# A change to a kernel

A Trainium2 kernel in Tile. Each change is traced through the code before it is run; then its result is given, and at the end why.

## The inputs

From the reference program:

~~~python
kernel_name = 'mk_decoder_postln_d1_seqx_r4_1e8efe'
~~~

The reference program's inputs, by name, type and shape:

~~~text
x: float32 [16, 112, 1024]
ctx_4096: float32 [16, 375, 1024]
L0_attn_w_gate: float32 [2752, 1024]
L0_attn_w_up: float32 [2752, 1024]
L0_attn_w_down: float32 [1024, 2752]
L0_xattn_Wq: float32 [1024, 1024]
L0_xattn_Wk: float32 [1024, 256]
L0_xattn_Wv: float32 [1024, 256]
L0_xattn_Wo: float32 [1024, 1024]
L0_ffn_qweight: int32 [1024, 128]
L0_ffn_qscale: float32 [8, 1024]
L0_ffn_qzeros: int32 [8, 1024]
~~~

## The kernel

This version passes the check below.

~~~python
from collections import deque
from contextlib import ExitStack, contextmanager
import concourse.bass as bass
import concourse.tile as tile
from concourse import mybir
from concourse.bass import ds, ts
from concourse.masks import make_identity
from concourse._compat import with_exitstack
F32 = mybir.dt.float32
BF16 = mybir.dt.bfloat16
I32 = mybir.dt.int32
U16 = mybir.dt.uint16
U8 = mybir.dt.uint8
I8 = mybir.dt.int8
AF = mybir.ActivationFunctionType
ALU = mybir.AluOpType
AX = mybir.AxisListType
PSUM = bass.MemoryType.PSUM
DRAM = bass.MemoryType.DRAM
P = 128
B, S, D = 16, 112, 1024
NT = B * S
TT = NT // P
KC = D // P
FF = 2752
TOPK = FF // 2
SK = 375
KP, NKP = 125, 3
NH, NKV, HD = 32, 8, 32
REP = NH // NKV
KVD = NKV * HD
GB = 2
GT = GB * S
NG = 8
EPS = 1e-5
SCALE = HD ** (-0.5)
GATE_CHUNKS = [(0, 464), (464, 464), (928, 456), (1384, 456), (1840, 456), (2296, 456)]
FH = FF // 2
UP_CHUNKS = [(h * FH + o, w) for h in range(2) for o, w in ((0, 512), (512, 512), (1024, 352))]
HK = -(-FH // P)
FULL, REST = FH // P, FH % P
NV = 928
NA = FF - NV
EARLY = 3
UNPACK = 4
PIECES = 4
def layer_norm(nc, pool, y, out, negh):
    norm_apply(nc, y, out, *norm_stats(nc, pool, y, negh))
def norm_stats(nc, pool, y, negh):
    n = y.shape[0]
    st = pool.tile([P, 2, 6], F32, tag="ln_st", name="ln_st")
    mv = pool.tile([P, 2], F32, tag="ln_mv", name="ln_mv")
    rstd = pool.tile([P, 1], F32, tag="ln_rstd", name="ln_rstd")
    for i in range(2):
        nc.vector.bn_stats(st[:n, i, :], y[:, ts(i, D // 2)])
    nc.vector.bn_aggr(mv[:n], st[:n].rearrange("p a b -> p (a b)"))
    nc.vector.tensor_scalar(rstd[:n], mv[:n, 1:2], EPS, None, ALU.add)
    nc.gpsimd.tensor_tensor(rstd[:n], rstd[:n], negh[:n], ALU.pow)
    return mv[:n, 0:1], rstd[:n]
def norm_apply(nc, y, out, mean, rstd):
    nc.vector.tensor_scalar(out, y, mean, rstd, ALU.subtract, ALU.mult)
@contextmanager
def as_written(nc, tc):
    block = nc.cur_bb.bb
    first = len(block.instructions)
    yield
    last = {}
    for ins in block.instructions[first:]:
        if ins.engine in last:
            tc.add_manual_dep(
                ins, last[ins.engine].name,
                mybir.DependencyInfo(mybir.DependencyClass.NoSync, mybir.DependencyReason.DATA),
                reason="as written",
            )
        last[ins.engine] = ins
def gates_keys_up(
    nc, tc, ident, xT, wg, wu, ctxT, wk, wv, s_d, m_d, hT_d, k_d, v_d, down, left, ps_g, ps_t
):
    io_ctx, search_ctx, w_ctx = (ExitStack() for _ in range(3))
    io = io_ctx.enter_context(tc.tile_pool(name="g_io", bufs=2, side="right"))
    kvp = left.enter_context(tc.tile_pool(name="g_kv", bufs=1, side="left"))
    work = search_ctx.enter_context(tc.tile_pool(name="g_work", bufs=1, side="left"))
    rows = search_ctx.enter_context(tc.tile_pool(name="g_rows", bufs=3, side="left"))
    small = search_ctx.enter_context(tc.tile_pool(name="g_small", bufs=3, side="left"))
    wpool = w_ctx.enter_context(tc.tile_pool(name="g_w", bufs=1, side="right"))
    one = work.tile([P, 1], I32, tag="one", name="one")
    nc.vector.memset(one, 1)
    unit = work.tile([P, 1], BF16, tag="unit", name="unit")
    nc.vector.memset(unit, 1.0)
    wg_sb = wpool.tile([P, KC, FF], F32, tag="wg", name="wg_sb")
    wk_sb = kvp.tile([P, KC, KVD], F32, tag="wk", name="wk_sb")
    wv_sb = kvp.tile([P, KC, KVD], F32, tag="wv", name="wv_sb")
    xts, acts = {}, {}
    def load_x(t, why):
        xts[t] = io.tile([P, KC, P], F32, tag="xT", name=f"{why}xT_{t}")
        nc.sync.dma_start(xts[t], xT[t])
    def gate_chunk(t, c):
        off, w = GATE_CHUNKS[c]
        if c == 0 and t + 1 < TT:
            load_x(t + 1, "g")
        pg = ps_g.tile([P, 512], F32, tag="pg", name=f"pg_{t}_{c}")
        for kc in range(KC):
            nc.tensor.matmul(
                pg[:, :w], xts[t][:, kc, :], wg_sb[:, kc, ds(off, w)],
                start=(kc == 0), stop=(kc == KC - 1),
            )
        def evacuate():
            s = io.tile([P, 512], F32, tag="s", name=f"s_{t}_{c}", bufs=4)
            nc.scalar.activation(s[:, :w], pg[:, :w], AF.Sigmoid)
            nc.vector.tensor_mul(s[:, :w], s[:, :w], pg[:, :w])
            nc.gpsimd.dma_start(s_d[t][:, ds(off, w)], s[:, :w])
        return evacuate
    ctxs = {}
    def load_ctx(b):
        ctxs[b] = kvp.tile([P, KC, SK], F32, tag="ctx", name=f"ctx_{b}", bufs=2)
        nc.sync.dma_start(ctxs[b], ctxT[b])
    def kv_unit(b, u):
        if u == 0 and b + 1 < B:
            load_ctx(b + 1)
        if u == 2 and b % 2 and b // 2 < len(UP_CHUNKS):
            off, w = UP_CHUNKS[b // 2]
            nc.sync.dma_start(wu_sb[0][:, :, ds(off, w)], wu[:, :, ds(off, w)])
        c = ctxs[b]
        pk = ps_g.tile([P, 512], F32, tag="pg", name=f"pk_{b}_{u}")
        if u < 2:
            n, w, to = P, SK, k_d[b, :, u, :]
            for kc in range(KC):
                nc.tensor.matmul(
                    pk[:, :SK], wk_sb[:, kc, ts(u, P)], c[:, kc, :],
                    start=(kc == 0), stop=(kc == KC - 1),
                )
        else:
            n, w, to = KP, KVD, v_d[b, :, u - 2, :]
            for kc in range(KC):
                nc.tensor.matmul(
                    pk[:KP, :KVD], c[:, kc, ts(u - 2, KP)], wv_sb[:, kc, :],
                    start=(kc == 0), stop=(kc == KC - 1),
                )
        def evacuate():
            o = kvp.tile([P, SK], F32, tag="kv", name=f"kv_{b}_{u}", bufs=2)
            nc.scalar.copy(o[:n, :w], pk[:n, :w])
            nc.gpsimd.dma_start(to, o[:n, :w])
        return evacuate
    ups = [(t, c) for t in range(TT) for c in range(len(UP_CHUNKS))]
    sm, turned = {}, {}
    def load_up(n):
        if n >= len(ups):
            return
        t, c = ups[n]
        off, w = UP_CHUNKS[c]
        if c == 0:
            load_x(t, "u")
        s = io.tile([P, 512], F32, tag="s", name=f"us_{t}_{c}", bufs=4)
        m = io.tile([P, 512], BF16, tag="um", name=f"um_{t}_{c}", bufs=2)
        nc.sync.dma_start(s[:, :w], s_d[t][:, ds(off, w)])
        nc.sync.dma_start(m[:, :w], m_d[t][:, ds(off, w)])
        nc.gpsimd.tensor_tensor(s[:, :w], s[:, :w], m[:, :w], ALU.mult)
        sm[t, c] = s
    to_load = deque()
    def load_down():
        if to_load:
            to_load.popleft()()
    def up_chunk(n):
        t, c = ups[n]
        off, w = UP_CHUNKS[c]
        if n == 0:
            load_up(0)
            for tag, many, bufs in (("wk", 4, 1), ("wv", 4, 1), ("ctx", 6, 2), ("ctx", 6, 2)):
                to_load.extend(down.place(kvp, tag, many, bufs))
        load_up(n + 1)
        load_down()
        pu = ps_g.tile([P, 512], F32, tag="pg", name=f"pu_{t}_{c}")
        for kc in range(KC):
            nc.tensor.matmul(
                pu[:, :w], xts[t][:, kc, :], wu_sb[0][:, kc, ds(off, w)],
                start=(kc == 0), stop=(kc == KC - 1),
            )
        def evacuate():
            s = sm[t, c]
            nc.vector.tensor_mul(s[:, :w], s[:, :w], pu[:, :w])
        return evacuate
    def turn(n):
        t, c = ups[n]
        off, w = UP_CHUNKS[c]
        h = sm.pop((t, c))
        k0, nk = off // FH * HK + off % FH // P, -(-w // P)
        pt = ps_t.tile([P, 4, P], F32, tag="pt", name=f"pt_{t}_{c}")
        hT = io.tile([P, 4, P], F32, tag="hT", name=f"hT_{t}_{c}", bufs=2)
        for k in range(nk):
            r = min(P, w - k * P)
            nc.tensor.transpose(pt[:r, k, :], h[:, ds(k * P, r)], ident)
        whole = w // P
        nc.scalar.copy(hT[:, :whole, :], pt[:, :whole, :])
        nc.gpsimd.dma_start(hT_d[t][:, k0 : k0 + whole, :], hT[:, :whole, :])
        if nk > whole:
            r = w % P
            nc.scalar.copy(hT[:r, whole, :], pt[:r, whole, :])
            nc.gpsimd.dma_start(hT_d[t][:r, k0 + whole, :], hT[:r, whole, :])
    state = {}
    def load_row(t):
        acts[t] = rows.tile([P, FF], F32, tag="a", name=f"a_{t}")
        nc.sync.dma_start(acts[t], s_d[t])
    def start(t):
        nc.scalar.activation(acts[t], acts[t], AF.Abs)
        st = {k: small.tile([P, 1], F32, tag=k, name=f"{k}_{t}") for k in ("nlt", "sgn")}
        for k in ("cand", "next", "rej"):
            st[k] = small.tile([P, 1], I32, tag=k, name=f"{k}_{t}")
        nc.vector.memset(st["cand"].bitcast(F32), 2.0)
        state[t] = st
    def count(t, bit):
        st, a = state[t], acts[t]
        cand = st["cand"].bitcast(F32)
        jv = work.tile([P, NV], U8, tag="jv", name=f"jv_{t}")
        ja = work.tile([P, NA], I8, tag="ja", name=f"ja_{t}")
        nc.scalar.activation(
            ja, a[:, NV:], AF.Sign, bias=cand, scale=-1.0, accum_out=st["sgn"]
        )
        nc.vector.tensor_scalar(
            jv, a[:, :NV], cand, -(TOPK - 1 - NA / 2), ALU.is_lt, ALU.add, accum_out=st["nlt"]
        )
        nc.vector.tensor_scalar(st["next"], st["cand"], (1 << bit) >> 1, None, ALU.bitwise_xor)
    def update(t, bit):
        st = state[t]
        nc.vector.tensor_scalar(st["rej"], st["nlt"], -2.0, st["sgn"], ALU.mult, ALU.is_lt)
        nc.vector.tensor_scalar(
            st["cand"], st["rej"], bit, st["next"], ALU.logical_shift_left, ALU.bitwise_xor
        )
    def finish(t):
        st, a = state.pop(t), acts.pop(t)
        e = work.tile([P, FF], BF16, tag="e", name=f"e_{t}")
        c = work.tile([P, FF], U16, tag="c", name=f"c_{t}")
        m = work.tile([P, FF], BF16, tag="m", name=f"m_{t}")
        late = c.bitcast(BF16)
        for k in ("p", "over", "left"):
            st[k] = small.tile([P, 1], F32, tag=k, name=f"{k}_{t}")
        cand = st["cand"].bitcast(F32)
        n = FF // PIECES
        def value():
            nc.vector.tensor_copy(st["p"], cand)
            nc.vector.tensor_tensor(st["cand"], st["p"].bitcast(I32), one, ALU.add)
            nc.vector.tensor_scalar(m, a, cand, None, ALU.is_lt, ALU.add, accum_out=st["nlt"])
            nc.vector.tensor_scalar(
                st["sgn"], st["nlt"], float(TOPK - 1), cand, ALU.is_le, ALU.mult
            )
            nc.vector.tensor_scalar(st["over"], st["nlt"], float(TOPK - 1), None, ALU.is_gt)
            nc.vector.tensor_scalar(st["left"], st["nlt"], -1.0, float(TOPK), ALU.mult, ALU.add)
            nc.vector.tensor_max(st["p"], st["p"], st["sgn"])
        def equal():
            nc.vector.tensor_scalar(e, a, st["p"], None, ALU.is_equal)
        def above():
            nc.vector.tensor_scalar(m, a, st["p"], None, ALU.is_gt)
        def rank(i):
            at = ts(i, n)
            nc.vector.tensor_tensor_scan(
                c[:, at], unit.to_broadcast([P, n]), e[:, at],
                c[:, i * n - 1 : i * n] if i else 0.0, ALU.mult, ALU.add,
            )
        def behind_left():
            nc.vector.tensor_scalar(
                st["left"], c[:, FF - 1 :], st["over"], st["left"], ALU.mult, ALU.add
            )
            nc.vector.tensor_scalar(late, c, st["left"], None, ALU.is_gt)
        def mask(i):
            at = ts(i, n)
            nc.gpsimd.tensor_tensor(e[:, at], e[:, at], late[:, at], ALU.mult)
            nc.gpsimd.tensor_tensor(m[:, at], m[:, at], e[:, at], ALU.add)
            if i == PIECES - 1:
                nc.gpsimd.dma_start(m_d[t], m)
                found.add(t)
        pieces.extend([value, equal, above])
        pieces.extend(lambda i=i: rank(i) for i in range(PIECES))
        pieces.append(behind_left)
        pieces.extend(lambda i=i: mask(i) for i in range(PIECES))
    wu_sb = []
    def swap():
        w_ctx.close()
        wpool = w_ctx.enter_context(tc.tile_pool(name="u_w", bufs=1, side="right"))
        wu_sb.append(wpool.tile([P, KC, FF], F32, tag="wu", name="wu_sb"))
    stream = deque()
    for t in range(TT):
        for c in range(len(GATE_CHUNKS)):
            stream.append((GATE_CHUNKS[c][1], lambda t=t, c=c: gate_chunk(t, c)))
        if t == TT - 2:
            stream.append((0, lambda: load_ctx(0)))
    stream.append((0, swap))
    for b in range(B):
        for u in range(2 + NKP):
            stream.append((SK if u < 2 else KVD, lambda b=b, u=u: kv_unit(b, u)))
    for n, (t, c) in enumerate(ups):
        stream.append((UP_CHUNKS[c][1] * 1.07, lambda n=n: up_chunk(n)))
    found, pieces = set(), deque()
    behind, to_turn = deque(), deque()
    def blocked():
        t = next((t for t in range(TT) if t not in found), None)
        return 0 if t is None else len(UP_CHUNKS) * (TT - t) + 1
    def settle(keep):
        while len(behind) > keep:
            evacuate, n = behind.popleft()
            evacuate()
            if n is not None:
                to_turn.append(n)
    def emit():
        at = len(ups) - len(stream)
        w, what = stream.popleft()
        while len(to_turn) > 1:
            turn(to_turn.popleft())
        evacuate = what()
        if evacuate:
            behind.append((evacuate, at if at >= 0 else None))
            settle(1)
        return w
    load_x(0, "g")
    for off, w in GATE_CHUNKS:
        for k in ([ts(i, 2) for i in range(KC // 2)] if off == 0 else [slice(0, KC)]):
            nc.sync.dma_start(wg_sb[:, k, ds(off, w)], wg[:, k, ds(off, w)])
    nc.sync.dma_start(wk_sb, wk)
    nc.sync.dma_start(wv_sb, wv)
    for _ in range(2 * len(GATE_CHUNKS) + 1):
        emit()
    half = 16
    ends = len(UP_CHUNKS) + PIECES + 1
    share = sum(w for w, _ in list(stream)[:-ends]) / (2 * half * TT)
    load_row(0)
    due = 0.0
    def beside():
        nonlocal due
        due += share
        if pieces:
            pieces.popleft()()
        while due > 0 and len(stream) > blocked():
            due -= emit()
    for j in range(TT + 1):
        new, old = (j if j < TT else None), (j - 1 if j else None)
        if new is not None:
            start(new)
        for i in range(half):
            bit_n, bit_o = 30 - i, 30 - half - i
            if new is not None:
                count(new, bit_n)
            if old is not None and i:
                update(old, bit_o + 1)
            if new is not None:
                beside()
            if old is not None and bit_o >= 0:
                count(old, bit_o)
            if new is not None:
                update(new, bit_n)
            if old is not None:
                beside()
            if i == 3 * half // 4 and j + 1 < TT:
                load_row(j + 1)
        if old is not None:
            finish(old)
    while pieces:
        pieces.popleft()()
        if len(pieces) % 2 and len(stream) > blocked():
            emit()
    search_ctx.close()
    to_load.extend(down.settle(left))
    while stream:
        emit()
        load_down()
    down.first_blocks()
    settle(0)
    while to_turn:
        turn(to_turn.popleft())
    w_ctx.close()
    io_ctx.close()
class Down:
    def __init__(self, nc, tc, negh, wd, hT_d, x, x1_d, ps):
        self.nc, self.tc, self.negh, self.wd, self.hT_d = nc, tc, negh, wd, hT_d
        self.x, self.x1_d, self.ps = x, x1_d, ps
        self.pairs = TT // 2
        self.parts = {"11": [], "21": []}
        self.asked = [(b, k) for b in ("11", "21") for k in range(HK)]
        self.n_blocks = 0
        self.live = {}
    def place(self, pool, tag, n, bufs):
        tile = pool.tile([P, n, 512], F32, tag=tag, name=f"wd_{len(self.asked)}", bufs=bufs)
        steps = []
        for i in range(n):
            b, k = self.asked.pop(0)
            if i and self.parts[b]:
                k0, a = self.parts[b][-1]
                self.parts[b][-1] = (k0, tile[:, i - (k - k0) : i + 1, :])
            else:
                self.parts[b].append((k, tile[:, i : i + 1, :]))
            at = (0 if b == "11" else FH) + k * P
            r = P if k < FULL else REST
            steps.append(
                lambda to=tile[:r, i, :], at=at, r=r: self.nc.sync.dma_start(
                    to, self.wd[ds(at, r), :512]
                )
            )
        return steps
    def chunk(self, b, k):
        k0, tile = [p for p in self.parts[b] if p[0] <= k][-1]
        return tile[:, k - k0, :]
    def settle(self, left):
        self.left = left
        self.a1 = left.enter_context(self.tc.tile_pool(name="d_a", bufs=1, side="left"))
        return self.place(self.a1, "wd", len(self.asked), 1)
    def block(self, t, h):
        pool = (self.a1, self.a2)[self.n_blocks // 4 % 2] if self.a2 else self.a1
        self.n_blocks += 1
        a = pool.tile([P, HK, P], F32, tag="h", name=f"h_{self.n_blocks}", bufs=4)
        h_d = self.hT_d[t]
        self.nc.sync.dma_start(a[:, :FULL, :], h_d[:, ds(h * HK, FULL), :])
        self.nc.sync.dma_start(a[:REST, FULL, :], h_d[:REST, h * HK + FULL, :])
        return a
    def first_blocks(self):
        self.a2 = None
        n = self.pairs
        self.order = [(j, h) for s in range(n + 1) for j, h in ((s, 0), (s - 1, 1)) if 0 <= j < n]
        self.ahead = deque(self.block(2 * j, h) for j, h in self.order[:3])
    def product(self, bank, a, b):
        for k in range(HK):
            r = P if k < FULL else REST
            self.nc.tensor.matmul(
                bank, a[:r, k, :], b(k)[:r],
                start=(k == 0), stop=(k == HK - 1),
            )
    def combine(self, engine, out, a, b, op):
        engine.tensor_tensor(out[:, :FULL], a[:, :FULL], b[:, :FULL], op)
        engine.tensor_tensor(out[:REST, FULL], a[:REST, FULL], b[:REST, FULL], op)
    def combine_parts(self, b, out, x, y, op):
        for k0, tile in self.parts[b]:
            n = tile.shape[1]
            full = min(n, FULL - k0)
            if full:
                self.nc.vector.tensor_tensor(
                    out(k0, tile)[:, :full], x(k0, tile)[:, :full], y(k0, tile)[:, :full], op
                )
            if full < n:
                self.nc.vector.tensor_tensor(
                    out(k0, tile)[:REST, full], x(k0, tile)[:REST, full],
                    y(k0, tile)[:REST, full], op,
                )
    def bank(self, name):
        return self.ps.tile([P, 512], F32, tag="pg", name=name)
    def first_passes(self):
        nc, tc = self.nc, self.tc
        acc = self.left.enter_context(tc.tile_pool(name="d_acc", bufs=1, side="left"))
        with ExitStack() as ctx:
            self.a2 = ctx.enter_context(tc.tile_pool(name="d_a2", bufs=1, side="left"))
            w = ctx.enter_context(tc.tile_pool(name="d_w", bufs=1, side="right"))
            n = self.pairs
            b12, b22, t2 = (w.tile([P, HK, 512], F32, tag=k, name=k) for k in ("b12", "b22", "t2"))
            self.c11, self.u, self.v = (
                [acc.tile([P, 512], F32, tag=f"{k}{j}", name=f"{k}_{j}") for j in range(n)]
                for k in ("c11", "u", "v")
            )
            def load_chunk(to, i, k):
                r = P if k < FULL else REST
                nc.sync.dma_start(to[:r, k, :], self.wd[ds(i * FH + k * P, r), 512:])
            others = deque((to, i, k) for k in range(HK) for i, to in enumerate((b12, b22)))
            for s, (j, h) in enumerate(self.order):
                if s + 3 < len(self.order):
                    jj, hh = self.order[s + 3]
                    self.ahead.append(self.block(2 * jj, hh))
                for _ in range(min(3, len(others))):
                    load_chunk(*others.popleft())
                if s == 9:
                    self.combine(nc.vector, b12, b22, b12, ALU.subtract)
                    self.combine_parts(
                        "11", lambda k, t: t2[:, k : k + t.shape[1]],
                        lambda k, t: b12[:, k : k + t.shape[1]], lambda k, t: t, ALU.add,
                    )
                if s == len(self.order) - 3:
                    self.load_sums(0)
                a = self.ahead.popleft()
                p = self.bank(f"m{1 + h}_{j}")
                self.product(p, a, lambda k: self.chunk(("11", "21")[h], k))
                if h == 0:
                    nc.scalar.copy(self.u[j], p)
                else:
                    nc.vector.tensor_add(self.c11[j], self.u[j], p)
            self.combine_parts(
                "11", lambda k, t: t, lambda k, t: b22[:, k : k + t.shape[1]],
                lambda k, t: t2[:, k : k + t.shape[1]], ALU.subtract,
            )
            self.combine_parts(
                "21", lambda k, t: t, lambda k, t: t2[:, k : k + t.shape[1]],
                lambda k, t: t, ALU.subtract,
            )
            for j in range(n):
                if j + 1 < n:
                    self.load_sums(j + 1)
                else:
                    self.a2 = None
                    self.load_rest(0)
                s2, s3, s4 = self.live.pop(j)
                p, q, r = (self.bank(f"m{i}_{j}") for i in (6, 3, 7))
                self.product(p, s2, lambda k: t2[:, k, :])
                nc.vector.tensor_add(self.u[j], self.u[j], p)
                self.product(q, s4, lambda k: b22[:, k, :])
                nc.vector.tensor_add(self.v[j], self.u[j], q)
                self.product(r, s3, lambda k: b12[:, k, :])
                nc.vector.tensor_add(self.u[j], self.u[j], r)
    def load_sums(self, j):
        v = self.nc.vector
        a11, a12, a21, a22 = (self.block(2 * j + i, h) for i in range(2) for h in range(2))
        self.combine(v, a22, a21, a22, ALU.add)
        self.combine(v, a21, a11, a21, ALU.subtract)
        self.combine(v, a22, a22, a11, ALU.subtract)
        self.combine(v, a12, a12, a22, ALU.subtract)
        self.live[j] = a22, a21, a12
    def load_rest(self, j):
        a21, a22 = (self.block(2 * j + 1, h) for h in range(2))
        self.combine(self.nc.vector, a21, a21, a22, ALU.add)
        self.live[j] = a21, a22
    def last_pass(self, beside):
        nc = self.nc
        with ExitStack() as ctx:
            ld = ctx.enter_context(self.tc.tile_pool(name="d_ld", bufs=4, side="right"))
            small = ctx.enter_context(self.tc.tile_pool(name="d_small", bufs=2, side="right"))
            def load_rows(j):
                ys = [ld.tile([P, D], F32, tag="y", name=f"y_{j}_{i}") for i in range(2)]
                for i, y in enumerate(ys):
                    nc.sync.dma_start(y, self.x[ts(2 * j + i, P), :])
                return ys
            def add_rows(j, ys):
                for i, h, c in ((0, 0, self.c11), (0, 1, self.v), (1, 1, self.u), (1, 0, self.u)):
                    y = ys[i][:, ts(h, 512)]
                    nc.gpsimd.tensor_tensor(y, y, c[j], ALU.add)
            def norm(j, i, y):
                layer_norm(nc, small, y, y, self.negh)
                nc.gpsimd.dma_start(self.x1_d[ts(2 * j + i, P), :], y)
            rows = {0: load_rows(0)}
            add_rows(0, rows[0])
            for j in range(self.pairs):
                if j + 1 < self.pairs:
                    self.load_rest(j + 1)
                s1, a22 = self.live.pop(j)
                y0, y1 = rows.pop(j)
                p, q = self.bank(f"m5_{j}"), self.bank(f"m4_{j}")
                self.product(p, s1, lambda k: self.chunk("11", k))
                nc.vector.tensor_add(y0[:, 512:], y0[:, 512:], p)
                nc.vector.tensor_add(y1[:, 512:], y1[:, 512:], p)
                norm(j, 0, y0)
                if j + 1 < self.pairs:
                    rows[j + 1] = load_rows(j + 1)
                self.product(q, a22, lambda k: self.chunk("21", k))
                nc.vector.tensor_tensor(y1[:, :512], y1[:, :512], q, ALU.subtract)
                norm(j, 1, y1)
                if j + 1 < self.pairs:
                    add_rows(j + 1, rows[j + 1])
                for step in beside[j]:
                    step()
def unpack_steps(nc, pool, w_sb, qw, qs, qz):
    w, n = D // 8, P // NG
    loaded = {}
    def by_place(a):
        return a.unsqueeze(1).to_broadcast([P, UNPACK, w])
    def load(i):
        q = pool.tile([P, w], I32, tag="q", name=f"q_{i}")
        zi = pool.tile([P, w], I32, tag="zi", name=f"zi_{i}")
        sc = pool.tile([P, w], F32, tag="sc", name=f"sc_{i}")
        nc.scalar.dma_start(q, qw[:, ts(i, w)])
        for g in range(NG):
            nc.scalar.dma_start(zi[ts(g, n), :], qz[g : g + 1, ts(i, w)].to_broadcast([n, w]))
            nc.scalar.dma_start(sc[ts(g, n), :], qs[g : g + 1, ts(i, w)].to_broadcast([n, w]))
        loaded[i] = q, zi, sc
    def compute(i):
        q, zi, sc = loaded.pop(i)
        zf = pool.tile([P, w], F32, tag="zf", name=f"zf_{i}", bufs=1)
        nc.vector.tensor_copy(zf, zi)
        for j0 in range(0, 8, UNPACK):
            b = pool.tile([P, UNPACK, w], I32, tag="b", name=f"b_{i}_{j0}", bufs=1)
            f = b.bitcast(F32)
            for j in range(UNPACK):
                nc.vector.tensor_scalar(
                    b[:, j, :], q, 4 * (j0 + j), 15, ALU.logical_shift_right, ALU.bitwise_and
                )
            nc.vector.tensor_tensor(f, b, by_place(zf), ALU.subtract)
            nc.vector.tensor_tensor(
                w_sb[:, j0 : j0 + UNPACK, ts(i, w)], f, by_place(sc), ALU.mult
            )
    return [[lambda i=i, step=step: step(i) for i in range(8)] for step in (load, compute)]
class Queries:
    def __init__(self, nc, tc, ctx, ident, x1_d, wq_sb, ps):
        self.nc, self.ident, self.x1_d, self.wq_sb, self.ps = nc, ident, x1_d, wq_sb, ps
        self.pool = ctx.enter_context(tc.tile_pool(name="q_work", bufs=1, side="right"))
        self.x1T, self.qT, self.xr = {}, {}, {}
    def fetch(self, g, bb):
        self.xr[g, bb] = self.pool.tile([S, D], F32, tag="xr", name=f"xr_{g}_{bb}")
        self.nc.sync.dma_start(self.xr[g, bb], self.x1_d[ds((g * GB + bb) * S, S), :])
    def rows(self, g, bb):
        nc = self.nc
        if bb == 0:
            self.x1T[g] = self.pool.tile([P, KC, GT], F32, tag="x1T", name=f"x1T_{g}")
            self.qT[g] = self.pool.tile([P, KC, GT], F32, tag="qT", name=f"qT_{g}", bufs=2)
        xr = self.xr.pop((g, bb))
        for k0 in range(0, KC, 4):
            pt = self.ps.tile([P, 4, S], F32, tag="pg", name=f"xrT_{g}_{bb}_{k0}")
            for k in range(4):
                nc.tensor.transpose(pt[:, k, :], xr[:, ts(k0 + k, P)], self.ident[:S, :S])
            nc.scalar.copy(self.x1T[g][:, k0 : k0 + 4, ts(bb, S)], pt)
    def chunk(self, g, mc):
        nc = self.nc
        pq = self.ps.tile([P, 512], F32, tag="pg", name=f"pq_{g}_{mc}")
        for kc in range(KC):
            nc.tensor.matmul(
                pq[:, :GT], self.wq_sb[:, kc, ts(mc, P)], self.x1T[g][:, kc, :],
                start=(kc == 0), stop=(kc == KC - 1),
            )
        nc.vector.tensor_scalar(self.qT[g][:, mc, :], pq[:, :GT], SCALE, None, ALU.mult)
def attention_and_ffn(nc, tc, ident, ident_b, negh, x1_d, k_d, v_d, queries, wf_sb, wo, out):
    with ExitStack() as ctx:
        const = ctx.enter_context(tc.tile_pool(name="a_const", bufs=1))
        wo_sb = const.tile([P, KC, D], F32, tag="wo", name="wo_sb")
        ld = ctx.enter_context(tc.tile_pool(name="a_ld", bufs=2))
        work = ctx.enter_context(tc.tile_pool(name="a_work", bufs=2))
        small = ctx.enter_context(tc.tile_pool(name="a_small", bufs=3))
        ps = queries.ps = ctx.enter_context(tc.tile_pool(name="ps", bufs=3, space=PSUM))
        ps_s = ctx.enter_context(tc.tile_pool(name="ps_s", bufs=1, space=PSUM))
        ps_o = ctx.enter_context(tc.tile_pool(name="ps_o", bufs=1, space=PSUM))
        batch, aTs = {}, {}
        def load_batch(b):
            kt = ld.tile([P, 2, SK], F32, tag="kT", name=f"kT_{b}")
            vt = ld.tile([KP, NKP, KVD], F32, tag="v", name=f"v_{b}")
            nc.sync.dma_start(kt, k_d[b])
            nc.sync.dma_start(vt, v_d[b])
            batch[b] = (kt, vt)
        def scores(b, c, r):
            kt = batch[b][0]
            q = queries.qT[b // GB]
            pr = work.tile([S, 4, SK], F32, tag="pr", name=f"pr_{b}_{c}_{r}", bufs=3)
            nmax = small.tile([S, 4], F32, tag="nmax", name=f"nmax_{b}_{c}_{r}", bufs=2)
            sums = small.tile([S, 4], F32, tag="sums", name=f"sums_{b}_{c}_{r}", bufs=4)
            sc = ps_s.tile([S, 4, 512], F32, tag="sc", name=f"sc_{b}_{c}_{r}")
            for i in range(4):
                nc.tensor.matmul(
                    sc[:, i, :SK], q[ts(i, HD), c * REP + r, ds((b % GB) * S, S)],
                    kt[ts(i, HD), c, :], start=True, stop=True,
                )
            for h in range(2):
                nc.vector.tensor_reduce(
                    nmax[:, ts(h, 2)], sc[:, ts(h, 2), :SK], AX.X, ALU.max, negate=True
                )
            for i in range(4):
                nc.scalar.activation(
                    pr[:, i, :], sc[:, i, :SK], AF.Exp, bias=nmax[:, i : i + 1],
                    accum_out=sums[:, i : i + 1],
                )
            return pr, sums
        def normalize(b, c, r, pr, sums):
            nc.vector.reciprocal(sums, sums)
            nc.gpsimd.tensor_tensor(
                pr, pr, sums.unsqueeze(2).to_broadcast([S, 4, SK]), ALU.mult
            )
            return pr
        tps = {}
        def probs_t(b, c, r, pr):
            if r == 0:
                tps[b, c] = work.tile(
                    [KP, NKP, 4, REP, S], F32, tag="tp", name=f"tp_{b}_{c}"
                )
            tp = tps[b, c]
            for k in range(NKP):
                pt = ps.tile([P, 4, S], F32, tag="pg", name=f"pt_{b}_{c}_{r}_{k}")
                for i in range(4):
                    nc.tensor.transpose(pt[:KP, i, :], pr[:, i, ts(k, KP)], ident[:S, :S])
                if k == 1:
                    nc.scalar.copy(tp[:, k, :, r, :], pt[:KP])
                else:
                    nc.vector.tensor_copy(tp[:, k, :, r, :], pt[:KP])
        sums_o = {}
        def values(b, c, k):
            _, vt = batch[b]
            tp = tps[b, c]
            if k == 0:
                sums_o[b, c] = ps_o.tile([P, REP, S], F32, tag="po", name=f"po_{b}_{c}")
            o = sums_o[b, c]
            for i in range(4):
                nc.tensor.matmul(
                    o[ts(i, HD)], vt[:, k, ts(4 * c + i, HD)], tp[:, k, i],
                    start=(k == 0), stop=(k == NKP - 1),
                )
            if k < NKP - 1:
                return
            del tps[b, c], sums_o[b, c]
            at = b * S
            while at < (b + 1) * S:
                t = at // P
                n = min((t + 1) * P, (b + 1) * S) - at
                if t not in aTs:
                    aTs[t] = work.tile([P, 2, REP, P], F32, tag="aT", name=f"aT_{t}", bufs=3)
                nc.scalar.copy(aTs[t][:, c, :, ds(at % P, n)], o[:, :, ds(at - b * S, n)])
                at += n
        class Tail:
            def __init__(self, t):
                self.t = t
                self.xt = ld.tile([P, D], F32, tag="x1", name=f"x1_{t}", bufs=3)
                nc.sync.dma_start(self.xt, x1_d[ts(t, P), :])
            def project(self, i):
                aT = aTs[self.t]
                pp = ps.tile([P, 512], F32, tag="pg", name=f"pp_{self.t}_{i}")
                for h in range(2):
                    for r in range(REP):
                        nc.tensor.matmul(
                            pp[:, :256], aT[:, h, r, :], wo_sb[:, h * REP + r, ts(i, 256)],
                            start=(h == 0 and r == 0), stop=(h == 1 and r == REP - 1),
                        )
                x = self.xt[:, ts(i, 256)]
                nc.vector.tensor_add(x, x, pp[:, :256])
                if i == 3:
                    del aTs[self.t]
            def project_halves(self, h, pp):
                aT = aTs[self.t]
                for i in range(2):
                    for r in range(REP):
                        nc.tensor.matmul(
                            pp[:, i, :], aT[:, h, r, :], wo_sb[:, h * REP + r, ts(i, 512)],
                            start=(h == 0 and r == 0), stop=(h == 1 and r == REP - 1),
                        )
                    if h == 1:
                        x = self.xt[:, ts(i, 512)]
                        nc.vector.tensor_add(x, x, pp[:, i, :])
            def stats(self):
                self.norm = norm_stats(nc, small, self.xt, negh)
            def normed(self):
                norm_apply(nc, self.xt, self.xt, *self.norm)
                self.xb = work.tile([P, D], BF16, tag="xb", name=f"xb_{self.t}", bufs=1)
                nc.vector.tensor_copy(self.xb, self.xt)
            def turn(self):
                self.x2T = work.tile([P, 8, P], BF16, tag="x2T", name=f"x2T_{self.t}", bufs=1)
                pt = ps.tile([P, 8, P], BF16, tag="pg", name=f"px2_{self.t}")
                by_place = self.xb.rearrange("t (p j) -> t j p", j=8)
                for j in range(8):
                    nc.tensor.transpose(pt[:, j, :], by_place[:, j, :], ident_b)
                nc.scalar.copy(self.x2T, pt)
            def packed(self):
                for i in range(2):
                    pf = ps.tile([P, 512], F32, tag="pg", name=f"pf_{self.t}_{i}")
                    for j in range(8):
                        nc.tensor.matmul(
                            pf, self.x2T[:, j, :], wf_sb[:, j, ts(i, 512)],
                            start=(j == 0), stop=(j == 7),
                        )
                    yb = work.tile([P, 512], BF16, tag="yb", name=f"yb_{self.t}_{i}")
                    nc.vector.tensor_copy(yb, pf)
                    x = self.xt[:, ts(i, 512)]
                    nc.gpsimd.tensor_tensor(x, x, yb, ALU.add)
            def store(self):
                norm_apply(nc, self.xt, self.xt, *self.norm)
                nc.sync.dma_start(out[ts(self.t, P), :], self.xt)
        units = [(b, c, r) for b in range(B) for c in range(2) for r in range(REP)]
        n_units = len(units)
        per_group = n_units // (B // GB)
        load_batch(0)
        by_head = wo.rearrange("p (c i) n -> p i c n", i=4)
        by_rep = wo_sb.rearrange("p (c r) n -> p r c n", r=REP)
        for i in range(4):
            for r in range(REP):
                nc.sync.dma_start(by_rep[ts(i, HD), r], by_head[ts(r, HD), i])
        asked, behind, light = deque((0, mc) for mc in range(EARLY, KC)), deque(), {}
        turned, fetched = GB, GB
        prs, tails = {}, {}
        done = 0
        def at(n, step):
            light.setdefault(n, []).append(step)
        def piece(n):
            i = next((i for i, (first, *_) in enumerate(behind) if first <= n), None)
            if i is None:
                return False
            _, tail, part = behind[i]
            del behind[i]
            if part < 4:
                tail.project(part)
                if part == 3:
                    at(n + 1, tail.stats)
                    at(n + 2, tail.normed)
                    at(n + 3, tail.turn)
                    behind.appendleft((n + 4, tail, 4))
            else:
                tail.packed()
                at(n + 1, tail.stats)
                at(n + 2, tail.store)
            return True
        def lights(n):
            for step in light.pop(n, []):
                step()
        for n in range(n_units):
            b, c, r = units[n]
            if (c, r) == (1, 0) and b + 1 < B:
                load_batch(b + 1)
            prs[n] = scores(b, c, r)
            if n:
                prs[n - 1] = normalize(*units[n - 1], *prs[n - 1])
            due = asked and n >= asked[0][0] * per_group + asked[0][1] - 2
            if due or (not piece(n) and asked):
                queries.chunk(*asked.popleft())
            if n > 1:
                probs_t(*units[n - 2], prs.pop(n - 2))
            for k in range(NKP):
                m = n - 3 - k
                if m < 0 or units[m][2] < REP - 1:
                    continue
                b, c, _ = units[m]
                while k == NKP - 1 and ((b + 1) * S - 1) // P - 3 in aTs:
                    piece(n)
                while k == 0 and c == 1 and (done + len(tails) + 1) * P <= (b + 1) * S:
                    tails[done + len(tails)] = Tail(done + len(tails))
                values(b, c, k)
                while k == NKP - 1 and c == 1 and (done + 1) * P <= (b + 1) * S:
                    tail = tails.pop(done)
                    behind.extend((n + 1, tail, i) for i in range(4))
                    done += 1
            if not asked and turned < B:
                queries.rows(turned // GB, turned % GB)
                turned += 1
                if turned % GB == 0:
                    asked.extend((turned // GB - 1, mc) for mc in range(KC))
            if fetched == turned < B:
                queries.fetch(fetched // GB, fetched % GB)
                fetched += 1
            lights(n)
        n = n_units
        b = B - 1
        prs[n - 1] = normalize(*units[n - 1], *prs[n - 1])
        values(b, 0, NKP - 1)
        probs_t(*units[n - 2], prs.pop(n - 2))
        while piece(n):
            pass
        tail = Tail(TT - 1)
        pp = ps_s.tile([P, 4, 512], F32, tag="sc", name="pp_last")
        lights(n)
        tail.project_halves(0, pp)
        lights(n + 1)
        probs_t(*units[n - 1], prs.pop(n - 1))
        lights(n + 2)
        for k in range(NKP):
            values(b, 1, k)
        lights(n + 3)
        tail.project_halves(1, pp)
        tail.stats()
        tail.normed()
        n += 4
        while behind or light:
            piece(n)
            lights(n)
            n += 1
        tail.turn()
        tail.packed()
        tail.stats()
        tail.store()
@with_exitstack
def kernel_body(
    ctx: ExitStack,
    tc: tile.TileContext,
    x: bass.AP,
    xT: bass.AP,
    ctxT: bass.AP,
    wg: bass.AP,
    wu: bass.AP,
    wd: bass.AP,
    wq: bass.AP,
    wk: bass.AP,
    wv: bass.AP,
    wo: bass.AP,
    qw: bass.AP,
    qs: bass.AP,
    qz: bass.AP,
    out: bass.AP,
):
    nc = tc.nc
    const = ctx.enter_context(tc.tile_pool(name="const", bufs=1))
    dram = ctx.enter_context(tc.tile_pool(name="dram", bufs=1, space=DRAM))
    ident = const.tile([P, P], F32, tag="ident", name="ident")
    make_identity(nc, ident)
    ident_b = const.tile([P, P], BF16, tag="ident_b", name="ident_b")
    nc.vector.tensor_copy(ident_b, ident)
    negh = const.tile([P, 1], F32, tag="negh", name="negh")
    nc.gpsimd.memset(negh, -0.5)
    s_d = [dram.tile([P, FF], F32, tag=f"s{t}", name=f"s_d{t}") for t in range(TT)]
    m_d = [dram.tile([P, FF], BF16, tag=f"m{t}", name=f"m_d{t}") for t in range(TT)]
    k_d = dram.tile([B, P, 2, SK], F32, tag="k", name="k_d")
    v_d = dram.tile([B, KP, NKP, KVD], F32, tag="v", name="v_d")
    x1_d = dram.tile([NT, D], F32, tag="x1", name="x1_d")
    hT_d = [dram.tile([P, 2 * HK, P], F32, tag=f"h{t}", name=f"hT_d{t}") for t in range(TT)]
    with as_written(nc, tc):
        with ExitStack() as psum:
            ps_g = psum.enter_context(tc.tile_pool(name="ps_g", bufs=6, space=PSUM))
            ps_t = psum.enter_context(tc.tile_pool(name="ps_t", bufs=2, space=PSUM))
            with ExitStack() as left:
                down = Down(nc, tc, negh, wd, hT_d, x, x1_d, ps_g)
                gates_keys_up(
                    nc, tc, ident, xT, wg, wu, ctxT, wk, wv, s_d, m_d, hT_d, k_d, v_d, down, left,
                    ps_g, ps_t,
                )
                down.first_passes()
                a_w = ctx.enter_context(tc.tile_pool(name="a_w", bufs=1, side="right"))
                wq_sb = a_w.tile([P, KC, D], F32, tag="wq", name="wq_sb")
                wf_sb = a_w.tile([P, 8, D], BF16, tag="wf", name="wf_sb")
                queries = Queries(nc, tc, ctx, ident, x1_d, wq_sb, ps_g)
                with tc.tile_pool(name="q", bufs=2, side="right") as q_pool:
                    def load_wq(i):
                        nc.scalar.dma_start(wq_sb[:, :, ts(i, D // 4)], wq[:, :, ts(i, D // 4)])
                    loads, computes = unpack_steps(nc, q_pool, wf_sb, qw, qs, qz)
                    beside = [[] for _ in range(TT // 2)]
                    for i, j in enumerate((1, 1, 2, 3, 4, 4, 5, 6)):
                        beside[j].append(computes[i])
                    for i, j in enumerate((0, 0, 1, 1, 2, 3, 4, 4)):
                        beside[j].append(loads[i])
                    for i in range(4):
                        beside[i // 2].append(lambda i=i: load_wq(i))
                    beside[4].append(lambda: queries.fetch(0, 0))
                    beside[5] += [lambda: queries.rows(0, 0), lambda: queries.fetch(0, 1)]
                    beside[6].append(lambda: queries.rows(0, 1))
                    down.last_pass(beside)
            for mc in range(EARLY):
                queries.chunk(0, mc)
        attention_and_ffn(nc, tc, ident, ident_b, negh, x1_d, k_d, v_d, queries, wf_sb, wo, out)
def _lay_out(i):
    import numpy as np
    def rows(w):
        return w.reshape(KC, P, -1).transpose(1, 0, 2)
    i = {k: np.asarray(v) for k, v in i.items()}
    x = i["x"].reshape(NT, D)
    wq = i["L0_xattn_Wq"].reshape(D, 2, 4, REP, HD).transpose(0, 1, 3, 2, 4).reshape(D, D)
    return {
        "x": x,
        "xT": x.reshape(TT, P, KC, P).transpose(0, 3, 2, 1),
        "ctxT": i["ctx_4096"].reshape(B, SK, KC, P).transpose(0, 3, 2, 1),
        "wg": rows(i["L0_attn_w_gate"].T),
        "wu": rows(i["L0_attn_w_up"].T),
        "wd": i["L0_attn_w_down"].T,
        "wq": rows(wq),
        "wk": rows(i["L0_xattn_Wk"]),
        "wv": rows(i["L0_xattn_Wv"]),
        "wo": rows(i["L0_xattn_Wo"]),
        "qw": i["L0_ffn_qweight"].T,
        "qs": i["L0_ffn_qscale"],
        "qz": i["L0_ffn_qzeros"],
    }
def kernel(**inputs):
    import numpy as _np
    import concourse.bacc as _bacc
    import concourse.tile as _tile
    from concourse import mybir as _mybir
    from concourse.bass_utils import run_bass_kernel_spmd as _run
    nc = _bacc.Bacc("TRN2", target_bir_lowering=False, num_devices=1)
    arrays, args = {}, []
    for name, a in _lay_out(inputs).items():
        a = _np.ascontiguousarray(a)
        arrays[f"in_{name}_dram"] = a
        args.append(nc.dram_tensor(f"in_{name}_dram", a.shape, _mybir.dt.from_np(a.dtype), kind="ExternalInput").ap())
    args.append(nc.dram_tensor("out_0_dram", (NT, D), F32, kind="ExternalOutput").ap())
    with _tile.TileContext(nc) as tc:
        kernel_body(tc, *args)
    r = _run(nc, [arrays], core_ids=[0])
    return r.results[0]["out_0_dram"].reshape(B, S, D)
~~~

## The check

Each version is built for the chip and then run in the instruction-level simulator with its race detector on. The run must end, and the outputs must be finite and agree with the reference within bounds. A version can fail by a data race, a semaphore race, a deadlock, NaN or inf, wrong values, a read of memory that it has not written, or a refusal by the build. The simulator fills memory that was never written with NaN and refuses most reads of bytes that still belong to an earlier tile. Tile gives a tile its slot at its first write; tiles of one tag take their slots in the order in which the code first writes them, while other ready work may be reordered; a deadlock over slots is found when the kernel is built.

## Change 1, to the kernel above

~~~diff
--- before.py
+++ after.py
@@ -689,8 +689,10 @@
                 nc.scalar.copy(aTs[t][:, c, :, ds(at % P, n)], o[:, :, ds(at - b * S, n)])
                 at += n
         class Tail:
+            live = 0
             def __init__(self, t):
                 self.t = t
+                Tail.live += 1
                 self.xt = ld.tile([P, D], F32, tag="x1", name=f"x1_{t}", bufs=3)
                 nc.sync.dma_start(self.xt, x1_d[ts(t, P), :])
             def project(self, i):
@@ -745,6 +747,7 @@
             def store(self):
                 norm_apply(nc, self.xt, self.xt, *self.norm)
                 nc.sync.dma_start(out[ts(self.t, P), :], self.xt)
+                Tail.live -= 1
         units = [(b, c, r) for b in range(B) for c in range(2) for r in range(REP)]
         n_units = len(units)
         per_group = n_units // (B // GB)
@@ -757,7 +760,7 @@
         asked, behind, light = deque((0, mc) for mc in range(EARLY, KC)), deque(), {}
         turned, fetched = GB, GB
         prs, tails = {}, {}
-        done = 0
+        done = soon = 0
         def at(n, step):
             light.setdefault(n, []).append(step)
         def piece(n):
@@ -791,6 +794,8 @@
             due = asked and n >= asked[0][0] * per_group + asked[0][1] - 2
             if due or (not piece(n) and asked):
                 queries.chunk(*asked.popleft())
+            if n == 0:
+                queries.chunk(*asked.popleft())
             if n > 1:
                 probs_t(*units[n - 2], prs.pop(n - 2))
             for k in range(NKP):
@@ -800,14 +805,16 @@
                 b, c, _ = units[m]
                 while k == NKP - 1 and ((b + 1) * S - 1) // P - 3 in aTs:
                     piece(n)
-                while k == 0 and c == 1 and (done + len(tails) + 1) * P <= (b + 1) * S:
-                    tails[done + len(tails)] = Tail(done + len(tails))
+                if k == 0 and c == 1:
+                    soon = (b + 1) * S // P
                 values(b, c, k)
                 while k == NKP - 1 and c == 1 and (done + 1) * P <= (b + 1) * S:
+                    if done not in tails:
+                        tails[done] = Tail(done)
                     tail = tails.pop(done)
                     behind.extend((n + 1, tail, i) for i in range(4))
                     done += 1
-            if not asked and turned < B:
+            if not asked and turned < B and n >= (turned // GB - 1) * per_group:
                 queries.rows(turned // GB, turned % GB)
                 turned += 1
                 if turned % GB == 0:
@@ -816,23 +823,27 @@
                 queries.fetch(fetched // GB, fetched % GB)
                 fetched += 1
             lights(n)
+            if done + len(tails) < soon and Tail.live < 3:
+                tails[done + len(tails)] = Tail(done + len(tails))
         n = n_units
         b = B - 1
         prs[n - 1] = normalize(*units[n - 1], *prs[n - 1])
         values(b, 0, NKP - 1)
         probs_t(*units[n - 2], prs.pop(n - 2))
-        while piece(n):
-            pass
         tail = Tail(TT - 1)
         pp = ps_s.tile([P, 4, 512], F32, tag="sc", name="pp_last")
-        lights(n)
+        def step(n):
+            while piece(n):
+                pass
+            lights(n)
+        step(n)
         tail.project_halves(0, pp)
-        lights(n + 1)
+        step(n + 1)
         probs_t(*units[n - 1], prs.pop(n - 1))
-        lights(n + 2)
+        step(n + 2)
         for k in range(NKP):
             values(b, 1, k)
-        lights(n + 3)
+        step(n + 3)
         tail.project_halves(1, pp)
         tail.stats()
         tail.normed()
~~~

### Trace

1. Hunks in order.
 - `Tail.live` counter: +1 in `__init__`, −1 in `store`. Host-side Python only, beside tag "x1" in `ld` (bufs=3).
 - `done = soon = 0`: a new host variable.
 - Extra `queries.chunk` at n == 0: one more "pg" PSUM tile, a write of `qT[0]`, a read of `x1T[0]` and `wq_sb`.
 - Tail creation moves from `values` k == 0 to the end of an iteration under `Tail.live < 3`, with a fallback when `done not in tails`.
 - `rows` gains `n >= (turned // GB - 1) * per_group`: tags "x1T", "qT" (bufs=2), "xr".
 - Ending: `Tail(TT - 1)` now precedes the draining. `step(n)` runs pieces and lights at 128..131.

2. Names. `Tail.live += 1` inside a method resolves `Tail` as a local of `attention_and_ffn` through the closure, so it is legal. `def step(n)` collides with nothing, because `step` in `at` and in `lights` is local to those functions. `soon` is assigned and read in the same function. These close at once.

3. Extra chunk at n=0. `asked` starts as (0,3)..(0,7). At n=0 `due` is 0 >= 1, false, and `piece(0)` returns False, so (0,3) is emitted and then the new line emits (0,4). Then n=1, 2, 3 emit 5, 6, 7. `scores(n)` in the first batch reads `qT[0]` chunk n; chunk 3 is emitted at n=0, before n=3. Each chunk writes a fresh "pg" tile with `start=(kc == 0)` and VectorE evacuates it. `asked` holds 5 entries, so the pop is safe. `x1T[0]` was written by rows(0,0) and rows(0,1). Closed.

4. The `rows` gate. Is `qT[g]` written before `qT[g-2]` is finished, so that VectorE would block ahead of the score reductions it must still run?
 - Group 1: rows at n=3 and 4 (gate 0), chunks at n=5..12.
 - Group 2: gate 16, rows at 16 and 17, first chunk at 18. The last read of `qT[0]` is scores(15).
 - In general the gate is 16(g−1), and the last score of group g−2 is at 16(g−1)−1, already issued.
 `x1T` has one slot; `not asked` means every chunk of the previous group is issued before `rows` writes it. "xr" has one slot; each fetch follows the rows call that read the previous tile. Closed by the gate arithmetic.

5. Does the later `rows` starve a group? Chunks become due at 16g+mc−2. To answer, the main slot is simulated. Tail t enters `behind` at n=8t+20 for t ≤ 6 and at 8t+28 for t ≥ 7 (batch 8 completes none).
 - t0 parts 21–24; chunks (2,3–5) at 25–27; packed 28; store 30.
 - t1 parts 29–32; (2,6), (2,7) at 33, 34; rows group 3 at 34, 35; packed 36; store 38.
 - t2 parts 37–40; (3,0–2) at 41–43; packed 44; store 46.
 - t3 parts 45–48; due chunks 49–53; rows group 4 at 53, 54; packed 54; store 56.
 - t4 parts 55–58; (4,0–1) at 59, 60; t5.0 at 61; packed t4 at 62; store 64.
 - t5.1 at 63; due 64–69; t5.2, t5.3 at 70, 71; packed 75; store 77.
 - t6 parts 72–74 and 76; (5,0–2) at 77–79; packed 80; store 82.
 - due 81–85; t7 parts 86–89; (6,0–2) at 90–92; packed 93; store 95.
 - t8 parts 94–96; due 97–101; t8.3 at 102; packed 106; store 108. Rows group 7 at 101, 102.
 - t9 parts 103–105, 107; (7,0) at 108; t10.0, t10.1 at 109, 110; due (7,1–7) at 111–117.
 - packed t9 at 118, store 120; t10.2, t10.3 at 119, 120; t11 parts 121–123, 125; packed t10 at 124, store 126; t12.0, t12.1 at 126, 127.
 Every chunk precedes the scores that read it; for example (7,1) at 111 is before 113. Closed.

6. The forcing loop `while ... - 3 in aTs: piece(n)` could spin for ever if `piece` returned False. Deadlines are 8t+32 for t ≤ 3 and 8t+40 after. Part 3 against deadline: t3 48/56, t6 76/88, t8 102/104, t9 107/112, t10 120/120. For t10 at n=120 the main slot runs part 3 and `del aTs` before the k loop tests it. The loop never spins, and "aT" with bufs=3 has a released slot for each new tile: aTs[13] starts at n=120 right after aTs[10] is projected.

7. "x1" slots. With `as_written`, the load and the store both go in program order on the sync queue, so a fourth load issued before the oldest store would wait on an instruction behind it. Is there such a point?
 Creation happens at 8t+18 for t ≤ 6 and 8t+26 after, if live < 3.
 - t0 18, t1 26, t2 34, t3 42 (t2 live), t5 58 (t3 stored at 56), t7 82 (`lights` stores t6 first).
 - t10 at 106: t8, t9 live, so live becomes 3; t8 stores at 108.
 - t11 at 114: t9, t10 live, becomes 3; t9 stores at 120.
 - t12 at 122: t10, t11 live, becomes 3; t10 stores at 126.
 - `Tail(TT - 1)` after the loop: t11, t12 live, becomes 3. Its slot is t10's, whose store was issued at 126.
 The fallback is never taken; t12 is created at 122 and popped at 124. Every load follows the store that frees its slot. Closed.

8. Ending. Entering n=128, `behind` holds t12.2, t12.3 and packed t11 (first 129); `light` holds t11.turn at 128.
 - step(128): t12.2, t12.3 run, scheduling stats 129, normed 130, turn 131, packed 132. Then t11.turn.
 - step(129): packed t11, scheduling stats 130 and store 131; then t12.stats.
 - step(130): t12.normed, then t11.stats. t12's `ln_mv` is read before the next one is made, and three slots exist.
 - step(131): t12.turn, t11.store. "x2T" has one slot and t11's reader was issued at 129; "xb" was freed by t11.turn at 128.
 - n becomes 132: packed t12, stats 133, store 134, and the loop ends with `light` empty.
 Then tail 13 turns after packed t12, so "x2T" is free. Its xb13 in `tail.normed()` follows t12.turn at 131. No light key is skipped.

9. Data at the end. `project_halves(0, pp)` reads `aT[:, 0]` of tile 13: columns from batch 14 (16) and batch 15 (112), written by values(14,0,2) at n=120 and by `values(b, 0, NKP - 1)` before it. The two open sums in `pp` lie in banks 0 and 1 of tag "sc". The pieces now interleaved use "pg" banks, which are different. The Trainium skill states that a `first_mm` clears only the bank it writes, so the sums survive.

10. Weighing. No fault was met. The riskiest new access is the `x1` load of `Tail(TT - 1)` ahead of the drain; t10's `Tail.live -= 1` with its store at n=126 closes it. Next is the single "x2T" slot in the ending, closed by packed t11 at 129 before t12.turn at 131. The forecast is a pass.

Verdict before the run: it passes the check (chance of passing: 93 in 100).

### Result

The version passed the check. It also gave the right result on a Trainium2 chip.

## Why change 1 passed

A near version deadlocked:

~~~text
DeadlockException: Deadlock detected!
Tile v_4_10851 (needed by I-10853, InstDMACopy from kernel.py::623) is waiting for a slot of tag 'v' of pool 'a_ld' (bufs=2); all of that tag's slots are held by v_2_10008, v_3_10418.
Tile qT_3_10709 (needed by I-10816, InstTensorScalarPtr from kernel.py::607) is waiting for a slot of tag 'qT' of pool 'q_work' (bufs=2); all of that tag's slots are held by qT_1_9606, qT_2_10061.
Tile px2_0_10840 (needed by I-10841, InstMatmult from kernel.py::731) is waiting for a slot of tag 'pg' of pool 'ps' (bufs=3); all of that tag's slots are held by pq_3_0_10807, pt_3_0_1_0_10817, pt_3_0_1_2_10829.
[cut]
~~~

From that version to this one (the hunks that bear on the fault; 6 others are left out):

~~~diff
--- before.py
+++ after.py
@@ -803,12 +806,14 @@
                 while k == NKP - 1 and ((b + 1) * S - 1) // P - 3 in aTs:
                     piece(n)
-                while k == 0 and c == 1 and (done + len(tails) + 1) * P <= (b + 1) * S:
-                    tails[done + len(tails)] = Tail(done + len(tails))
+                if k == 0 and c == 1:
+                    soon = (b + 1) * S // P
                 values(b, c, k)
                 while k == NKP - 1 and c == 1 and (done + 1) * P <= (b + 1) * S:
+                    if done not in tails:
+                        tails[done] = Tail(done)
                     tail = tails.pop(done)
                     behind.extend((n + 1, tail, i) for i in range(4))
                     done += 1
-            if not asked and turned < B:
+            if not asked and turned < B and n >= (turned // GB - 1) * per_group:
                 queries.rows(turned // GB, turned % GB)
                 turned += 1
~~~

The tightest place is the two-slot "qT" tag. VectorE writes `self.qT[g][:, mc, :]`, and that tile can take its slot only after the last scores reading `qT[g-2]`. VectorE also runs the score reductions and two of each unit's three "pt" evacuations, in code order.

In the near version, `if not asked and turned < B:` let rows run ahead. Retracing it: with the extra chunk at n=0, (2,7) falls at n=25, rows of group 3 at 25 and 26, and (3,0) at n=27. Scores 28 to 31 still had to read `qT_1`. The VectorE write of `qT_3` waits for them. `pq_3_0` and the two VectorE-evacuated tiles `pt_3_0_1_0` and `pt_3_0_1_2` (unit 25, emitted at n=27) then hold all three "pg" slots, so TensorE stops at `px2_0` before it reaches those scores. The message names exactly these tiles. `v_4` is likely a consequence.

Now `n >= (turned // GB - 1) * per_group` holds group g's rows until 16(g−1), after the last score of group g−2 at 16(g−1)−1. Here (3,0) is emitted at n=41.

The original kernel lacked the gate. Without the extra chunk its (3,0) falls at n=33, after scores 31, so timing alone protected it. The deciding rule comes from the code, and the message confirms it.

The trace in hindsight. The forecast was right. Step 4 decided it: it asked the very question that the near version fails, whether VectorE would block on `qT` ahead of reductions it must still run, and closed it with the gate arithmetic.

Recounted: (2,6), (2,7) at 33 and 34, t10.3 at 120 against deadline 120, t10's store at 126, and the lights at 128 to 131 all hold.

Step 10 ranks the `x1` load and "x2T" as riskiest and leaves out "qT", which the near run shows to be the real edge. The pass settles the build-time slot questions of steps 6 to 8. No step rested on left-out lines.

To carry over. When work is pulled earlier in a software-pipelined loop, count when the first write to each rotating tile is emitted against the last read of the tile whose slot it takes. If that read comes later in the code, check whether the blocked engine also frees the PSUM slots the reader's engine needs to get there.
